# A change to a kernel

A Trainium2 kernel in Tile. Each change is traced through the code before it is run; then its result is given, and at the end why.

## The inputs

The reference program's inputs, by name, type and shape:

~~~text
L0_attn_x: float32 [1, 2048, 256]
L0_attn_W_qkv: float32 [256, 768]
L0_attn_W_o: float32 [256, 256]
L0_ffn_w_gate_up: float32 [2048, 256]
L0_ffn_w_proj: float32 [256, 1024]
L1_attn_Wq: float32 [256, 256]
L1_attn_bq: float32 [256]
L1_attn_Wk: float32 [256, 256]
L1_attn_bk: float32 [256]
L1_attn_Wv: float32 [256, 256]
L1_attn_bv: float32 [256]
L1_attn_Wo: float32 [256, 256]
L1_attn_bo: float32 [256]
L1_ffn_w_gate: float32 [256, 1024]
L1_ffn_w_up: float32 [256, 1024]
L1_ffn_w_down: float32 [1024, 256]
~~~

## The kernel

This version passes the check below. Parts that the changes do not touch are left out, as marked.

~~~python
# ... lines 1 to 5 stand in the diff
from concourse import mybir
from concourse._compat import with_exitstack
from concourse.masks import make_identity
F32 = mybir.dt.float32
BF16 = mybir.dt.bfloat16
AF = mybir.ActivationFunctionType
ALU = mybir.AluOpType
AX = mybir.AxisListType
PSUM = bass.MemoryType.PSUM
P = 128
S = 2048
E = 256
DC = E // P
H = 16
D = E // H
SLOT = 32
G = 4
F = 1024
FC = F // P
CH = 512
NCH = S // CH
T = CH // P
MASK = -1.0e30
RB = D
RM = D + 1
@with_exitstack
def macaron_kernel(ctx: ExitStack, tc: tile.TileContext, a, out):
    nc = tc.nc
    cpool = ctx.enter_context(tc.tile_pool(name="const", bufs=1))
    wpool = ctx.enter_context(tc.tile_pool(name="weights", bufs=1))
    xpool = ctx.enter_context(tc.tile_pool(name="x", bufs=1))
    ps2 = ctx.enter_context(tc.tile_pool(name="ps2", bufs=2, space=PSUM))
    ps3 = ctx.enter_context(tc.tile_pool(name="ps3", bufs=3, space=PSUM))
    ps1 = ctx.enter_context(tc.tile_pool(name="ps1", bufs=1, space=PSUM))
    def ps_pair(name):
        return ps2.tile([P, 2, CH], F32, tag="pair", name=name)
    def ps_one(name):
# ... lines 43 to 98 stand in the diff
        nc.scalar.activation(aw, wb, AF.Abs)
        sg = qp.tile([P, 512], BF16, tag="sg", name=f"sg{i}")
# ... lines 101 to 106 stand in the diff
        nc.vector.scalar_tensor_tensor(big, sc, 257.0 / 512.0, aw, ALU.mult, ALU.is_lt)
        q = qp.tile([P, 512], BF16, tag="q", name=f"q{i}")
        nc.vector.tensor_tensor(q, big, sg, ALU.mult)
        wh = qp.tile([P, 512], BF16, tag="wh", name=f"wh{i}")
        nc.vector.tensor_tensor(wh, q, sc, ALU.mult)
        df = qp.tile([P, 512], BF16, tag="df", name=f"df{i}")
        nc.vector.tensor_tensor(df, wh, wb, ALU.subtract)
# ... lines 114 to 185 stand in the diff
            for dc in range(DC):
                nc.tensor.matmul(
                    pg[:, half, :],
                    lhsT=wgu[:, dc, half * F + f * P : half * F + (f + 1) * P],
                    rhs=xn[:, dc, :],
                    start=dc == 0,
                    stop=dc == DC - 1,
                )
        return pg
    def down(h, w, dc, name):
        po = ps_one(f"po_{name}_{dc}")
        for f in range(FC):
            nc.tensor.matmul(
                po,
                lhsT=w[:, f, dc * P : (dc + 1) * P],
                rhs=h[:, f, :],
                start=f == 0,
# ... lines 203 to 286 stand in the diff
            va = [
                kv.tile([P, T, H * VW + SLOT - VW], F32, tag=f"va{c}", name=f"va{layer}_{c}")
                for c in range(NCH)
            ]
            qtok = [
# ... lines 292 to 308 stand in the diff
                nc.gpsimd.memset(qt[:, :, :, RM : RM + 1], 0.0)
                if layer == 0:
                    for t in range(T):
                        nc.gpsimd.tensor_copy(qt[:, t, :, RB], slope4)
                for t in range(T):
                    tt = c * T + t
                    kt = ktok[tt % 2]
                    def project(lo, hi):
                        pp = ps_one(f"pp{layer}_{tt}_{lo}")[:, 0 : hi - lo]
                        for dc in range(DC):
                            nc.tensor.matmul(
                                pp,
                                lhsT=xn[:, dc, t * P : (t + 1) * P],
                                rhs=wqkv[:, dc, lo:hi],
                                start=dc == 0,
                                stop=layer == 0 and dc == DC - 1,
                            )
                        if layer == 1:
                            nc.tensor.matmul(
                                pp,
                                lhsT=ones_m[0:1, :],
                                rhs=b_qkv[:, lo:hi],
# ... lines 331 to 334 left out
                    qk = project(0, 2 * E).rearrange("p (h d) -> p h d", d=D)
                    if layer == 0:
# ... lines 337 to 341 left out
                    else:
# ... lines 343 to 349 left out
                        turned = ap.tile([P, 2 * H, D], F32, tag="rs", bufs=1, name=f"rs{tt}")
# ... lines 351 to 364 left out
                    pv = project(2 * E, 3 * E)
                    nc.scalar.copy(
                        va[c][:, t, 0 : H * VW].rearrange("p (h d) -> p h d", d=VW)[:, :, 0:D],
                        pv.rearrange("p (h d) -> p h d", d=D),
                    )
                    yield
                    pt = ps_one(f"ptk{layer}_{tt}").rearrange("p (g s) -> p g s", g=G)
                    for g in range(G):
# ... lines 373 to 377 left out
                    nc.scalar.copy(kT[c][:, :, t * P : (t + 1) * P], pt)
                    yield
                    pt = ps_one(f"ptq{layer}_{tt}").rearrange("p (g s) -> p g s", g=G)
                    for g in range(G):
# ... lines 382 to 385 left out
                        )
                    nc.scalar.copy(qT[:, :, t * P : (t + 1) * P], pt)
                    yield
            mxs = {}
            def mx_unit(n, t, kc, slots):
                c, g = divmod(n, G)
                if n not in mxs:
# ... lines 393 to 398 stand in the diff
                    nc.tensor.matmul(
                        pq,
                        lhsT=qTs[c][r0 : r0 + SLOT, g, t * P : (t + 1) * P],
                        rhs=kT[kc][r0 : r0 + SLOT, g, 0:w],
                        start=True,
                        stop=True,
                    )
                    to = mx[:, t, hh, kc : kc + 1]
                    if kc < c:
                        nc.vector.tensor_reduce(to, pq, AX.X, ALU.max)
                    else:
                        junk = ap.tile(
                            [P, CH], BF16, tag="junk", bufs=1, name=f"jk{layer}_{n}_{t}_{hh}"
                        )
                        nc.vector.tensor_tensor_reduce(
                            out=junk[:, 0:w],
                            in0=pq,
                            in1=mask_w[:, CH - w : CH],
                            scale=1.0,
                            scalar=MASK,
                            op0=ALU.add,
                            op1=ALU.max,
                            accum_out=to,
                        )
            def mx_end(n):
                c, g = divmod(n, G)
# ... lines 425 to 430 left out
                if layer == 0:
                    nc.gpsimd.tensor_tensor(
                        qt[:, :, hs, RM],
                        neg,
                        base4[:, c, hs].unsqueeze(1).to_broadcast([P, T, 4]),
                        ALU.add,
# ... lines 437 to 440 left out
            def mx_turn(n):
                c, g = divmod(n, G)
                pt = ps_one(f"ptm{layer}_{n}")
                for t in range(T):
# ... lines 445 to 449 left out
                qM = ap.tile([P, CH], F32, tag="qM", bufs=3, name=f"qM{layer}_{n}")
                nc.scalar.copy(qM, pt)
                qMs[n] = qM
            def st_pair(n, kb, hp):
                c, g = divmod(n, G)
                kc, t = divmod(kb, T)
                lo = t * P if kc == c else 0
                ps = ps_pair(f"pst{layer}_{n}_{kb}_{hp}")
                for i in range(2):
                    r0 = (2 * hp + i) * SLOT
                    nc.tensor.matmul(
                        ps[:, i, lo:CH],
# ... lines 462 to 480 stand in the diff
                    for i in range(2):
                        h = 4 * g + 2 * hp + i
                        nc.scalar.activation(
                            pT[:, i, lo:CH],
                            ps[:, i, lo:CH],
                            AF.Exp,
                            bias=alibi[:, h, off : off + 1],
                            scale=0.25,
# ... lines 489 to 535 stand in the diff
                else:
# ... lines 537 to 542 stand in the diff
            mx_cum = []
            for n in range(NG):
                c = n // G
                mx_list += [(n, t, kc) for t in range(T) for kc in range(c + 1)]
                mx_cum.append(len(mx_list))
            at_list = []
            at_cum = []
            for n in range(NG):
                at_cum.append(len(at_list))
                at_list += [(n, kb) for kb in range((n // G + 1) * T)]
            knots = [max(a - LEAD, -1) + 1e-6 * n for n, a in enumerate(at_cum)]
            def target(i):
                if i >= knots[-1]:
                    return mx_cum[-1]
                return int(np.interp(i, knots, mx_cum))
            later = []
            now = [0]
            def at(steps, fn, *args):
                later.append((now[0] + steps, fn, args))
            def run_due(all_of=False):
                while True:
                    due = [x for x in later if all_of or x[0] <= now[0]]
                    if not due:
                        return
# ... lines 567 to 605 stand in the diff
                    mx_next((0, 1))
                if last:
                    av_part(*last, 0)
                pTs[0] = st_pair(n, kb, 0)
                if more > 0:
                    mx_next((2, 3))
# ... lines 612 to 666 stand in the diff
    rel = (p + P * (off - (NCH - 1) * T) - CH // 2).astype(f32)
# ... lines 668 to 682 stand in the diff
        "jcol": np.ascontiguousarray(np.arange(S, dtype=f32).reshape(S // P, P).T),
# ... lines 684 to 693 stand in the diff
    from concourse import mybir as _mybir
    from concourse.bass_utils import run_bass_kernel_spmd as _run
    v = {k: np.asarray(x) for k, x in inputs.items()}
    def grouped(w):
        return w.reshape(FC // 4, P, 4, -1).transpose(0, 2, 1, 3).reshape(F, -1)
    arrays = {
        "xT": v["L0_attn_x"][0].T,
# ... lines 701 to 707 stand in the diff
        "w_d1": grouped(v["L1_ffn_w_down"]),
        "w_qkv1": np.concatenate(
# ... lines 710 to 716 stand in the diff
    arrays = {f"in_{k}": np.ascontiguousarray(x) for k, x in arrays.items()}
    nc = _bacc.Bacc("TRN2", target_bir_lowering=False, num_devices=1)
    args = {
        k[3:]: nc.dram_tensor(k, x.shape, _mybir.dt.from_np(x.dtype), kind="ExternalInput").ap()
        for k, x in arrays.items()
    }
    out = nc.dram_tensor("out_dram", (E, S), F32, kind="ExternalOutput").ap()
# ... lines 724 to 726 left out
    return np.ascontiguousarray(r.results[0]["out_dram"].T)[None]
~~~

## The check

Each version is built for the chip and then run in the instruction-level simulator with its race detector on. The run must end, and the outputs must be finite and agree with the reference within bounds. A version can fail by a data race, a semaphore race, a deadlock, NaN or inf, wrong values, a read of memory that it has not written, or a refusal by the build. The simulator fills memory that was never written with NaN and refuses most reads of bytes that still belong to an earlier tile. Tile gives a tile its slot at its first write; tiles of one tag take their slots in the order in which the code first writes them, while other ready work may be reordered; a deadlock over slots is found when the kernel is built.

## Change 1, to the kernel above

~~~diff
--- before.py
+++ after.py
@@ -1,5 +1,5 @@
+from collections import deque
 from contextlib import ExitStack
-import ml_dtypes
 import numpy as np
 import concourse.bass as bass
 import concourse.tile as tile
@@ -43,56 +43,71 @@
         return ps3.tile([P, CH], F32, tag="one", name=name)
     def ps_acc(name):
         return ps1.tile([P, CH], F32, tag="acc", name=name)
-    xs = []
-    for c in range(NCH):
-        x = xpool.tile([P, DC, CH], F32, tag=f"x{c}", name=f"x{c}")
-        nc.sync.dma_start(
-            out=x, in_=a["xT"][:, c * CH : (c + 1) * CH].rearrange("(dc p) s -> p dc s", p=P)
+    ctx.enter_context(
+        tc.manual_schedule(
+            engines={
+                mybir.EngineType.PE,
+                mybir.EngineType.Activation,
+                mybir.EngineType.DVE,
+                mybir.EngineType.Pool,
+            }
         )
-        xs.append(x)
+    )
+    xs = [xpool.tile([P, DC, CH], F32, tag=f"x{c}", name=f"x{c}") for c in range(NCH)]
+    xns = [xpool.tile([P, DC, CH], F32, tag=f"xn{c}", name=f"xn{c}") for c in range(NCH)]
+    def load_x(c, engine):
+        engine.dma_start(
+            out=xs[c], in_=a["xT"][:, c * CH : (c + 1) * CH].rearrange("(dc p) s -> p dc s", p=P)
+        )
     ident = cpool.tile([P, P], F32, name="ident")
     make_identity(nc, ident)
-    mask_w = cpool.tile([P, CH], F32, name="mask_w")
+    mask_w = cpool.tile([P, CH], BF16, name="mask_w")
     nc.gpsimd.memset(mask_w, 0.0)
     nc.gpsimd.affine_select(
         out=mask_w[:, CH - P : CH], in_=mask_w[:, CH - P : CH], compare_op=ALU.is_ge, fill=MASK,
         base=0, pattern=[[-1, P]], channel_multiplier=1,
     )
+    half_m = cpool.tile([P, P], BF16, name="half_m")
+    nc.vector.memset(half_m, 0.0)
+    nc.vector.memset(half_m[0:64, 0:64], 1.0)
+    nc.vector.memset(half_m[64:128, 64:128], 1.0)
     mean_m = cpool.tile([P, P], F32, name="mean_m")
     nc.vector.memset(mean_m, 1.0 / E)
     ones_m = cpool.tile([P, P], F32, name="ones_m")
     nc.vector.memset(ones_m, 1.0)
-    half_m = cpool.tile([P, P], BF16, name="half_m")
-    nc.vector.memset(half_m, 0.0)
-    nc.vector.memset(half_m[0:64, 0:64], 1.0)
-    nc.vector.memset(half_m[64:128, 64:128], 1.0)
     eps_ln = cpool.tile([P, 1], F32, name="eps_ln")
     nc.vector.memset(eps_ln, 1e-5)
     eps_rms = cpool.tile([P, 1], F32, name="eps_rms")
-    nc.vector.memset(eps_rms, float(np.finfo(np.float32).eps))
-    den_m = cpool.tile([P, P], F32, name="den_m")
-    nc.sync.dma_start(out=den_m, in_=a["den_m"])
-    key_of = cpool.tile([P, P // SLOT, P], BF16, name="key_of")
-    nc.sync.dma_start(out=key_of, in_=a["key_of"])
-    after = cpool.tile([P, P // SLOT, P], BF16, name="after")
-    nc.sync.dma_start(out=after, in_=a["after"])
-    slope4 = cpool.tile([P, H], F32, name="slope4")
-    nc.sync.dma_start(out=slope4, in_=a["slope4"])
-    base4 = cpool.tile([P, NCH, H], F32, name="base4")
-    nc.sync.dma_start(out=base4, in_=a["base4"])
-    alibi = cpool.tile([P, H, T * NCH], F32, name="alibi")
-    nc.sync.dma_start(out=alibi, in_=a["alibi"])
-    jcol = cpool.tile([P, S // P], F32, name="jcol")
-    nc.sync.dma_start(out=jcol, in_=a["jcol"])
-    cos_t = cpool.tile([P, S // P, D], F32, name="cos_t")
-    nc.sync.dma_start(out=cos_t, in_=a["cos"])
-    sin_t = cpool.tile([P, S // P, D], F32, name="sin_t")
-    nc.sync.dma_start(out=sin_t, in_=a["sin"])
+    nc.vector.memset(eps_rms, 4 * float(np.finfo(np.float32).eps))
+    lpool = ctx.enter_context(tc.tile_pool(name="ln", bufs=1))
     ffn0_scope = ExitStack()
     w0pool = ffn0_scope.enter_context(tc.tile_pool(name="weights0", bufs=1, side="right"))
     wgu0 = w0pool.tile([P, DC, 2 * F], F32, name="wgu0")
     wp0 = w0pool.tile([P, FC, E], F32, name="wp0")
-    def quantize(raw, dst, qp, i):
+    slope4 = w0pool.tile([P, H], F32, name="slope4")
+    base4 = w0pool.tile([P, NCH, H], F32, name="base4")
+    alibi = w0pool.tile([P, H, T * NCH], F32, name="alibi")
+    jcol = w0pool.tile([P, S // P], F32, name="jcol")
+    raw_scope = ExitStack()
+    rp = raw_scope.enter_context(tc.tile_pool(name="quant_raw", bufs=6))
+    qp = raw_scope.enter_context(tc.tile_pool(name="quant", bufs=3))
+    def quantize(i):
+        if i < 4 * DC:
+            n, dc = (0, 2, 1, 3)[i // DC], i % DC
+            raw = rp.tile([P, 512], F32, tag="raw", name=f"raw{i}")
+            nc.sync.dma_start(
+                out=raw, in_=a["w_gu0"][dc * P : (dc + 1) * P, n * 512 : (n + 1) * 512]
+            )
+            dst = wgu0[:, dc, n * 512 : (n + 1) * 512]
+        else:
+            n = i - 4 * DC
+            raw = rp.tile([P, 2, E], F32, tag="raw", name=f"raw{i}")
+            nc.sync.dma_start(
+                out=raw,
+                in_=a["w_p0"][n * 2 * P : (n + 1) * 2 * P, :].rearrange("(fc p) d -> p fc d", p=P),
+            )
+            raw = raw.rearrange("p f d -> p (f d)")
+            dst = wp0[:, 2 * n : 2 * n + 2, :].rearrange("p f d -> p (f d)")
         wb = qp.tile([P, 512], BF16, tag="wb", name=f"wb{i}")
         nc.vector.tensor_copy(wb, raw)
         aw = qp.tile([P, 512], BF16, tag="aw", name=f"aw{i}")
@@ -101,6 +116,7 @@
         nc.scalar.activation(sg, wb, AF.Sign)
         ps = ps_one(f"psq{i}")
         nc.tensor.matmul(ps, lhsT=half_m, rhs=aw, start=True, stop=True)
+        yield
         sc = qp.tile([P, 512], BF16, tag="sc", name=f"sc{i}")
         nc.vector.tensor_scalar(sc, ps, 1.0 / 64.0, 1e-8, ALU.mult, ALU.max)
         big = qp.tile([P, 512], BF16, tag="big", name=f"big{i}")
@@ -114,72 +130,49 @@
         wq = qp.tile([P, 512], BF16, tag="wq", name=f"wq{i}")
         nc.vector.tensor_tensor(wq, wb, df, ALU.add)
         nc.scalar.copy(dst, wq)
-    with tc.tile_pool(name="quant_raw", bufs=4) as rp, tc.tile_pool(name="quant", bufs=2) as qp:
-        i = 0
-        for n in range(2 * F // 512):
-            for dc in range(DC):
-                raw = rp.tile([P, 512], F32, tag="raw", name=f"rawg{dc}{n}")
-                nc.sync.dma_start(
-                    out=raw, in_=a["w_gu0"][dc * P : (dc + 1) * P, n * 512 : (n + 1) * 512]
-                )
-                quantize(raw, wgu0[:, dc, n * 512 : (n + 1) * 512], qp, i)
-                i += 1
-        for n in range(FC // 2):
-            raw = rp.tile([P, 2, E], F32, tag="raw", name=f"rawp{n}")
-            nc.sync.dma_start(
-                out=raw,
-                in_=a["w_p0"][n * 2 * P : (n + 1) * 2 * P, :].rearrange("(fc p) d -> p fc d", p=P),
-            )
-            quantize(
-                raw.rearrange("p f d -> p (f d)"),
-                wp0[:, 2 * n : 2 * n + 2, :].rearrange("p f d -> p (f d)"),
-                qp,
-                i,
-            )
-            i += 1
+        yield
     def load_attn(layer):
         wqkv = wpool.tile([P, DC, 3 * E], F32, tag="wqkv", name=f"wqkv{layer}")
-        nc.scalar.dma_start(
-            out=wqkv, in_=a[f"w_qkv{layer}"].rearrange("(dc p) f -> p dc f", p=P)
-        )
-        wo = wpool.tile([P, G, E], F32, tag="wo", name=f"wo{layer}")
-        nc.scalar.dma_start(out=wo, in_=a[f"w_o{layer}"].rearrange("(g p) d -> p g d", p=P))
+        nc.sync.dma_start(out=wqkv, in_=a[f"w_qkv{layer}"].rearrange("(dc p) f -> p dc f", p=P))
+        wo = wpool.tile([P, G // 2, E], F32, tag="wo", name=f"wo{layer}")
+        nc.sync.dma_start(out=wo, in_=a[f"w_o{layer}"].rearrange("(q p) d -> p q d", p=P))
         return wqkv, wo
-    attn_w = {0: load_attn(0)}
-    b_qkv = wpool.tile([1, 3 * E], F32, name="b_qkv")
-    nc.gpsimd.dma_start(out=b_qkv, in_=a["b_qkv1"])
-    b_o = wpool.tile([P, DC], F32, name="b_o")
-    nc.gpsimd.dma_start(out=b_o, in_=a["b_o1"])
-    def layernorm_pieces(c, lp, name, bufs=1):
-        x = xs[c]
-        pm = ps_one(f"pm_{name}")
-        for dc in range(DC):
-            nc.tensor.matmul(pm, lhsT=mean_m, rhs=x[:, dc, :], start=dc == 0, stop=dc == DC - 1)
-        xc = lp.tile([P, DC, CH], F32, tag="xc", bufs=bufs, name=f"xc_{name}")
-        nc.vector.tensor_tensor(
-            xc, x, pm.unsqueeze(1).to_broadcast([P, DC, CH]), ALU.subtract
-        )
-        xn = lp.tile([P, DC, CH], F32, tag="xn", bufs=bufs, name=f"xn_{name}")
-        nc.scalar.activation(xn, xc, AF.Square)
-        yield
-        pv = ps_one(f"pv_{name}")
-        for dc in range(DC):
-            nc.tensor.matmul(pv, lhsT=mean_m, rhs=xn[:, dc, :], start=dc == 0, stop=dc == DC - 1)
-        sd = lp.tile([P, CH], F32, tag="sd", bufs=bufs, name=f"sd_{name}")
-        nc.scalar.activation(sd, pv, AF.Sqrt, bias=eps_ln)
-        nc.vector.reciprocal(sd, sd)
-        nc.vector.tensor_tensor(
-            xn, xc, sd.unsqueeze(1).to_broadcast([P, DC, CH]), ALU.mult
-        )
-        yield
-        return xn
-    def layernorm(c, lp, name):
-        pieces = layernorm_pieces(c, lp, name, bufs=2)
-        while True:
-            try:
-                next(pieces)
-            except StopIteration as end:
-                return end.value
+    background = deque()
+    held = deque()
+    pending = [0] * NCH
+    def pull():
+        if background and next(background[0], "end") == "end":
+            background.popleft()
+    def ready(c):
+        while pending[c]:
+            pull()
+    def layernorm(c, name):
+        pending[c] += 1
+        def pieces():
+            x, xn = xs[c], xns[c]
+            s = lpool.tile([P, CH], F32, tag="s", bufs=2, name=f"s_{name}")
+            nc.gpsimd.tensor_tensor(s, x[:, 0, :], x[:, 1, :], ALU.add)
+            yield
+            pm = ps_one(f"pm_{name}")
+            nc.tensor.matmul(pm, lhsT=mean_m, rhs=s, start=True, stop=True)
+            xc = lpool.tile([P, DC, CH], F32, tag="xc", name=f"xc_{name}")
+            nc.vector.tensor_tensor(
+                xc, x, pm.unsqueeze(1).to_broadcast([P, DC, CH]), ALU.subtract
+            )
+            nc.scalar.activation(xn, xc, AF.Square)
+            v = lpool.tile([P, CH], F32, tag="s", bufs=2, name=f"v_{name}")
+            nc.gpsimd.tensor_tensor(v, xn[:, 0, :], xn[:, 1, :], ALU.add)
+            yield
+            pv = ps_one(f"pv_{name}")
+            nc.tensor.matmul(pv, lhsT=mean_m, rhs=v, start=True, stop=True)
+            sd = lpool.tile([P, CH], F32, tag="s", bufs=2, name=f"sd_{name}")
+            nc.scalar.activation(sd, pv, AF.Sqrt, bias=eps_ln)
+            nc.vector.reciprocal(sd, sd)
+            yield
+            nc.vector.tensor_tensor(xn, xc, sd.unsqueeze(1).to_broadcast([P, DC, CH]), ALU.mult)
+            pending[c] -= 1
+            yield
+        return pieces()
     def gate_up(xn, wgu, f, name):
         pg = ps_pair(f"pg_{name}")
         for half in range(2):
@@ -203,84 +196,141 @@
                 stop=f == FC - 1,
             )
         return po
-    def ffn0(c, lp, hp, name):
-        xn = layernorm(c, lp, name)
-        h = hp.tile([P, FC, CH], F32, tag="h", name=f"h_{name}")
-        pss = ps_acc(f"pss_{name}")
+    def member(xn, wgu, f, to, hp, name):
+        pg = gate_up(xn, wgu, f, f"{name}_{f}")
+        sl = hp.tile([P, CH], F32, tag="sl", bufs=2, name=f"sl_{name}_{f}")
+        nc.scalar.activation(sl, pg[:, 0, :], AF.Silu)
+        nc.vector.tensor_tensor(to, sl, pg[:, 1, :], ALU.mult)
+    def steps0(c, h, hp, name):
+        ss = hp.tile([P, CH], F32, tag="ss", bufs=2, name=f"ss_{name}")
         for f in range(FC):
-            pg = gate_up(xn, wgu0, f, f"{name}_{f}")
-            sl = hp.tile([P, CH], F32, tag="sl", bufs=3, name=f"sl_{name}_{f}")
-            nc.scalar.activation(sl, pg[:, 0, :], AF.Silu)
-            nc.vector.tensor_tensor(h[:, f, :], sl, pg[:, 1, :], ALU.mult)
-            sq = hp.tile([P, CH], F32, tag="sq", bufs=3, name=f"sq_{name}_{f}")
-            nc.gpsimd.tensor_tensor(sq, h[:, f, :], h[:, f, :], ALU.mult)
-            nc.tensor.matmul(pss, lhsT=ones_m, rhs=sq, start=f == 0, stop=f == FC - 1)
-        inv = hp.tile([P, CH], F32, tag="inv", bufs=2, name=f"inv_{name}")
-        nc.scalar.activation(inv, pss, AF.Sqrt, bias=eps_rms, scale=1.0 / F)
+            member(xns[c], wgu0, f, h[:, f, :], hp, name)
+            if f == 0:
+                nc.gpsimd.tensor_tensor(ss, h[:, f, :], h[:, f, :], ALU.mult)
+            else:
+                sq = hp.tile([P, CH], F32, tag="sq", bufs=2, name=f"sq_{name}_{f}")
+                nc.scalar.activation(sq, h[:, f, :], AF.Square)
+                nc.gpsimd.tensor_tensor(ss, ss, sq, ALU.add)
+            yield
+        return ss
+    def tail0(c, h, ss, hp, name):
+        pss = ps_one(f"pss_{name}")
+        nc.tensor.matmul(pss, lhsT=ones_m, rhs=ss, start=True, stop=True)
+        inv = hp.tile([P, CH], F32, tag="inv", name=f"inv_{name}")
+        nc.scalar.activation(inv, pss, AF.Sqrt, bias=eps_rms, scale=4.0 / F)
         nc.vector.reciprocal(inv, inv)
+        yield
         for dc in range(DC):
             po = down(h, wp0, dc, name)
             y = hp.tile([P, CH], F32, tag="y", bufs=2, name=f"y_{name}_{dc}")
             nc.vector.tensor_tensor(y, po, inv, ALU.mult)
-            nc.vector.scalar_tensor_tensor(
-                xs[c][:, dc, :], y, 0.5, xs[c][:, dc, :], ALU.mult, ALU.add
-            )
-    def ffn1(c, lp, hp, name):
-        wgu1, wd1 = w1
-        xn = layernorm(c, lp, name)
-        h = hp.tile([P, FC, CH], F32, tag="h", name=f"h_{name}")
+            nc.gpsimd.tensor_tensor(xs[c][:, dc, :], y, xs[c][:, dc, :], ALU.add)
+            yield
+    def steps1(c, h, hp, name, sparse):
         for q in range(FC // 4):
             hr = hp.tile([P, 4, CH], F32, tag="hr", bufs=2, name=f"hr_{name}_{q}")
             for r in range(4):
-                pg = gate_up(xn, wgu1, 4 * q + r, f"{name}_{q}{r}")
-                sl = hp.tile([P, CH], F32, tag="sl", bufs=3, name=f"sl_{name}_{q}{r}")
-                nc.scalar.activation(sl, pg[:, 0, :], AF.Silu)
-                nc.vector.tensor_tensor(hr[:, r, :], sl, pg[:, 1, :], ALU.mult)
-            ab = hp.tile([P, 4, CH], F32, tag="ab", bufs=2, name=f"ab_{name}_{q}")
-            nc.scalar.activation(ab, hr, AF.Abs)
-            ge = hp.tile([P, 6, CH], BF16, tag="ge", bufs=2, name=f"ge_{name}_{q}")
-            at = 0
-            for m in range(3):
-                n = 3 - m
-                nc.vector.tensor_tensor(
-                    ge[:, at : at + n, :],
-                    ab[:, m : m + 1, :].to_broadcast([P, n, CH]),
-                    ab[:, m + 1 : 4, :],
-                    ALU.is_ge,
-                )
-                at += n
-            ct = hp.tile([P, 4, CH], BF16, tag="ct", bufs=2, name=f"ct_{name}_{q}")
-            nc.vector.tensor_tensor(ct[:, 0, :], ge[:, 0, :], ge[:, 1, :], ALU.add)
-            nc.vector.tensor_tensor(ct[:, 0, :], ct[:, 0, :], ge[:, 2, :], ALU.add)
-            nc.vector.tensor_tensor(ct[:, 1, :], ge[:, 0, :], ge[:, 3, :], ALU.subtract)
-            nc.vector.tensor_tensor(ct[:, 1, :], ct[:, 1, :], ge[:, 4, :], ALU.subtract)
-            nc.vector.tensor_tensor(ct[:, 2:4, :], ge[:, 1:3, :], ge[:, 3:5, :], ALU.add)
-            nc.vector.tensor_tensor(ct[:, 2, :], ct[:, 2, :], ge[:, 5, :], ALU.subtract)
-            nc.vector.tensor_tensor(ct[:, 3, :], ct[:, 3, :], ge[:, 5, :], ALU.add)
-            for r, (bound, op) in enumerate(
-                ((2.0, ALU.is_ge), (-1.0, ALU.is_le), (0.0, ALU.is_le), (1.0, ALU.is_le))
-            ):
-                nc.vector.scalar_tensor_tensor(
-                    h[:, 4 * q + r, :], ct[:, r, :], bound, hr[:, r, :], op, ALU.mult
-                )
+                member(xns[c], w1[0], 4 * q + r, hr[:, r, :], hp, name)
+                if r == 3:
+                    sparse.append(sparsify(h[:, 4 * q : 4 * q + 4, :], hr, hp, f"{name}_{q}"))
+                yield
+    def sparsify(h, hr, hp, name):
+        ab = hp.tile([P, 4, CH], F32, tag="ab", bufs=1, name=f"ab_{name}")
+        nc.scalar.activation(ab, hr, AF.Abs)
+        ge = hp.tile([P, 6, CH], BF16, tag="ge", bufs=2, name=f"ge_{name}")
+        at = 0
+        for m in range(3):
+            n = 3 - m
+            nc.vector.tensor_tensor(
+                ge[:, at : at + n, :],
+                ab[:, m : m + 1, :].to_broadcast([P, n, CH]),
+                ab[:, m + 1 : 4, :],
+                ALU.is_ge,
+            )
+            at += n
+            if m == 0:
+                yield
+        ct = hp.tile([P, 4, CH], BF16, tag="ct", bufs=2, name=f"ct_{name}")
+        nc.gpsimd.tensor_tensor(ct[:, 0, :], ge[:, 0, :], ge[:, 1, :], ALU.add)
+        nc.gpsimd.tensor_tensor(ct[:, 0, :], ct[:, 0, :], ge[:, 2, :], ALU.add)
+        nc.gpsimd.tensor_tensor(ct[:, 1, :], ge[:, 0, :], ge[:, 3, :], ALU.subtract)
+        nc.gpsimd.tensor_tensor(ct[:, 1, :], ct[:, 1, :], ge[:, 4, :], ALU.subtract)
+        yield
+        nc.vector.tensor_tensor(ct[:, 2:4, :], ge[:, 1:3, :], ge[:, 3:5, :], ALU.add)
+        nc.vector.tensor_tensor(ct[:, 2, :], ct[:, 2, :], ge[:, 5, :], ALU.subtract)
+        nc.vector.tensor_tensor(ct[:, 3, :], ct[:, 3, :], ge[:, 5, :], ALU.add)
+        bounds = ((2.0, ALU.is_ge), (-1.0, ALU.is_le), (0.0, ALU.is_le), (1.0, ALU.is_le))
+        for r in (2, 3, 0, 1):
+            bound, op = bounds[r]
+            nc.vector.scalar_tensor_tensor(h[:, r, :], ct[:, r, :], bound, hr[:, r, :], op, ALU.mult)
+            if r == 3:
+                yield
+        yield
+    def tail1(c, h, name):
+        yield
         for dc in range(DC):
-            po = down(h, wd1, dc, name)
+            po = down(h, w1[1], dc, name)
             nc.vector.scalar_tensor_tensor(
                 xs[c][:, dc, :], po, 0.5, xs[c][:, dc, :], ALU.mult, ALU.add
             )
-    def attention(layer):
+            yield
+    def feed_forwards(stages):
+        with tc.tile_pool(name=f"ffn_{stages[0][1]}", bufs=1) as hp:
+            tail = None
+            for s, (kind, stage) in enumerate(stages):
+                when = (0, 1, 3) if kind == 0 else (0, 2, 4)
+                for c in range(NCH):
+                    ready(c)
+                    name = f"{stage}_{c}"
+                    h = hp.tile([P, FC, CH], F32, tag="h", bufs=2, name=f"h_{name}")
+                    sparse = deque()
+                    if kind == 0:
+                        work = steps0(c, h, hp, name)
+                    else:
+                        work = steps1(c, h, hp, name, sparse)
+                    for f in range(FC):
+                        next(work)
+                        if tail:
+                            if f in tail[0]:
+                                next(tail[1])
+                            if f == tail[0][-1]:
+                                tail[2]()
+                                tail = None
+                        for k in range(2):
+                            if sparse and next(sparse[0], "end") == "end":
+                                sparse.popleft()
+                        if quants:
+                            for k in range(2):
+                                next(quants[0])
+                            quants.popleft()
+                        pull()
+                        if len(background) > 1 and not sparse:
+                            pull()
+                    if kind == 0:
+                        try:
+                            next(work)
+                        except StopIteration as end:
+                            rest = tail0(c, h, end.value, hp, name)
+                    else:
+                        rest = tail1(c, h, name)
+                    for p in sparse:
+                        for _ in p:
+                            pass
+                    def done(c=c, s=s):
+                        if s == len(stages) - 1:
+                            ending(c, stages[s][1])
+                        else:
+                            background.append(layernorm(c, f"{stages[s + 1][1]}_{c}"))
+                    tail = (when, rest, done)
+            for _ in tail[1]:
+                pass
+            tail[2]()
+    def attention(layer, following):
         wqkv, wo = attn_w[layer]
         VW = D + 1
-        engines = {
-            mybir.EngineType.PE,
-            mybir.EngineType.Activation,
-            mybir.EngineType.DVE,
-            mybir.EngineType.Pool,
-        }
         with ExitStack() as st:
             kv = st.enter_context(tc.tile_pool(name=f"kv{layer}", bufs=1))
             ap = st.enter_context(tc.tile_pool(name=f"at{layer}", bufs=2))
-            st.enter_context(tc.manual_schedule(engines=engines))
             kT = [
                 kv.tile([P, G, CH], F32, tag=f"kT{c}", name=f"kT{layer}_{c}") for c in range(NCH)
             ]
@@ -292,17 +342,19 @@
                 kv.tile([P, T, H, SLOT], F32, tag=f"qt{i}", name=f"qt{layer}_{i}") for i in range(2)
             ]
             ktok = [kv.tile([P, H, SLOT], F32, tag=f"kt{i}", name=f"kt{layer}_{i}") for i in range(2)]
-            for c in range(NCH):
-                nc.gpsimd.memset(va[c], 1.0)
             for i in range(2):
                 nc.gpsimd.memset(qtok[i], 0.0)
                 nc.gpsimd.memset(ktok[i], 0.0)
                 nc.gpsimd.memset(ktok[i][:, :, RM : RM + 1], 1.0)
+            for c in range(NCH):
+                nc.gpsimd.memset(va[c], 1.0)
+            acc = ps_acc(f"pav{layer}")
             qTs = {}
             qMs = {}
-            yTs = {}
+            zts = {}
+            zs = {}
             def prep(c):
-                xn = yield from layernorm_pieces(c, ap, f"a{layer}_{c}")
+                xn = xns[c]
                 qt = qtok[c % 2]
                 qT = ap.tile([P, G, CH], F32, tag="qT", bufs=2, name=f"qT{layer}_{c}")
                 qTs[c] = qT
@@ -393,6 +445,7 @@
                     mxs[n] = ap.tile([P, T, 4, NCH], F32, tag="mx", name=f"mx{layer}_{n}")
                 mx = mxs[n]
                 w = (t + 1) * P if kc == c else CH
+                pqs = []
                 for hh in slots:
                     r0 = hh * SLOT
                     pq = ps_one(f"pq{layer}_{n}_{t}_{kc}_{hh}")[:, 0:w]
@@ -462,19 +515,8 @@
                         lhsT=kT[kc][r0 : r0 + SLOT, g, t * P : (t + 1) * P],
                         rhs=qMs[n][r0 : r0 + SLOT, lo:CH],
                         start=True,
-                        stop=kc < c,
+                        stop=True,
                     )
-                if kc == c:
-                    for j in range(P // SLOT):
-                        for i in range(2):
-                            r0 = (2 * hp + i) * SLOT
-                            nc.tensor.matmul(
-                                ps[:, i, lo : lo + (j + 1) * SLOT],
-                                lhsT=key_of[r0 : r0 + SLOT, j, :],
-                                rhs=after[r0 : r0 + SLOT, j, 0 : (j + 1) * SLOT],
-                                start=False,
-                                stop=j == P // SLOT - 1,
-                            )
                 pT = ap.tile([P, 2, CH], F32, tag="pT", bufs=5, name=f"pT{layer}_{n}_{kb}_{hp}")
                 if layer == 0:
                     off = kb - c * T + (NCH - 1) * T
@@ -489,47 +531,68 @@
                         )
                 else:
                     nc.scalar.activation(pT[:, :, lo:CH], ps[:, :, lo:CH], AF.Exp, scale=0.25)
+                if kc == c:
+                    nc.gpsimd.affine_select(
+                        out=pT[:, :, lo : lo + P],
+                        in_=pT[:, :, lo : lo + P],
+                        compare_op=ALU.is_ge,
+                        fill=0.0,
+                        base=0,
+                        pattern=[[0, 2], [1, P]],
+                        channel_multiplier=-1,
+                    )
                 return pT
-            def av_part(n, kb, pTs, acc, part):
+            def av_part(n, kb, pTs, part):
                 c, g = divmod(n, G)
                 kc, t = divmod(kb, T)
                 lo = t * P if kc == c else 0
                 mid = (lo + CH) // 2 if CH - lo > CH // 2 else CH
                 a, b = ((lo, mid), (mid, CH))[part]
-                if a == b:
-                    return
-                for hh in range(4):
-                    v0 = (4 * g + hh) * VW
-                    nc.tensor.matmul(
-                        acc[hh * SLOT : (hh + 1) * SLOT, a:b],
-                        lhsT=va[kc][:, t, v0 : v0 + SLOT],
-                        rhs=pTs[hh // 2][:, hh % 2, a:b],
-                        start=kb == 0 and part == 0,
-                        stop=kb == (c + 1) * T - 1,
-                        skip_group_check=True,
+                if a < b:
+                    for hh in range(4):
+                        v0 = (4 * g + hh) * VW
+                        nc.tensor.matmul(
+                            acc[hh * SLOT : (hh + 1) * SLOT, a:b],
+                            lhsT=va[kc][:, t, v0 : v0 + SLOT],
+                            rhs=pTs[hh // 2][:, hh % 2, a:b],
+                            start=kb == 0 and part == 0,
+                            stop=kb == (c + 1) * T - 1,
+                            skip_group_check=True,
+                        )
+                if part == 0 and kc == c:
+                    divide(n, t)
+            def divide(n, t):
+                c, g = divmod(n, G)
+                q, r = divmod(g, 2)
+                if (c, q) not in zts:
+                    zts[c, q] = ap.tile(
+                        [P, CH // SLOT, SLOT], F32, tag="zt", name=f"zt{layer}_{c}_{q}"
                     )
-            def sums_end(n, acc):
-                y = ap.tile([P, CH], F32, tag="y", name=f"y{layer}_{n}")
-                nc.scalar.copy(y, acc)
-                return y
-            def divide(n, y):
-                c, g = divmod(n, G)
-                if g == 0:
-                    yTs[c] = ap.tile([P, G, CH], F32, tag="yT", bufs=1, name=f"yT{layer}_{c}")
-                pden = ps_one(f"pden{layer}_{n}")
-                nc.tensor.matmul(pden, lhsT=den_m, rhs=y, start=True, stop=True)
-                rd = ap.tile([P, CH], F32, tag="rd", bufs=1, name=f"rd{layer}_{n}")
-                nc.vector.reciprocal(rd, pden)
-                nc.gpsimd.tensor_tensor(yTs[c][:, g, :], y, rd, ALU.mult)
+                yt = ap.tile([P, P // SLOT, SLOT], F32, tag="yt", bufs=3, name=f"yt{layer}_{n}_{t}")
+                nc.vector.transpose(
+                    yt.rearrange("p b s -> p (b s)"), acc[:, t * P : (t + 1) * P]
+                )
+                rd = ap.tile([P, P // SLOT], F32, tag="rd", bufs=3, name=f"rd{layer}_{n}_{t}")
+                nc.vector.reciprocal(rd, yt[:, :, D])
+                nc.gpsimd.tensor_tensor(
+                    zts[c, q][:, t * T : (t + 1) * T, r * D : (r + 1) * D],
+                    yt[:, :, 0:D],
+                    rd.unsqueeze(2).to_broadcast([P, P // SLOT, D]),
+                    ALU.mult,
+                )
+            def turn_back(c, q):
+                if q == 0:
+                    zs[c] = ap.tile([P, G // 2, CH], F32, tag="z", bufs=1, name=f"z{layer}_{c}")
+                nc.vector.transpose(zs[c][:, q, :], zts.pop((c, q)).rearrange("p b s -> p (b s)"))
             def output(c, dc):
                 po = ps_one(f"pwo{layer}_{c}_{dc}")
-                for g in range(G):
+                for q in range(G // 2):
                     nc.tensor.matmul(
                         po,
-                        lhsT=wo[:, g, dc * P : (dc + 1) * P],
-                        rhs=yTs[c][:, g, :],
-                        start=g == 0,
-                        stop=g == G - 1,
+                        lhsT=wo[:, q, dc * P : (dc + 1) * P],
+                        rhs=zs[c][:, q, :],
+                        start=q == 0,
+                        stop=q == G // 2 - 1,
                     )
                 if layer == 0:
                     nc.vector.tensor_tensor(xs[c][:, dc, :], po, xs[c][:, dc, :], ALU.add)
@@ -537,6 +600,8 @@
                     nc.vector.scalar_tensor_tensor(
                         xs[c][:, dc, :], po, b_o[:, dc : dc + 1], xs[c][:, dc, :], ALU.add, ALU.add
                     )
+                if dc == DC - 1:
+                    (held if c else background).append(layernorm(c, f"{following}_{c}"))
             NG = NCH * G
             LEAD = 3
             mx_list = []
@@ -567,39 +632,45 @@
                     later.remove(due[0])
                     due[0][1](*due[0][2])
             prepared = {}
-            def pull(c, k):
-                for _ in range(k):
-                    if c < NCH and c in prepared:
-                        if next(prepared[c], "end") == "end":
-                            del prepared[c]
-                            return
+            def drain(c):
+                while c in prepared:
+                    if next(prepared[c], "end") == "end":
+                        del prepared[c]
             pos = [0]
             def mx_next(slots):
                 n, t, kc = mx_list[pos[0]]
-                while n // G in prepared:
-                    pull(n // G, 1)
+                drain(n // G)
                 mx_unit(n, t, kc, slots)
                 if 3 in slots:
                     pos[0] += 1
                     if pos[0] == mx_cum[n]:
                         mx_end(n)
                         at(1, mx_turn, n)
+            ready(0)
             prepared[0] = prep(0)
-            pull(0, 1000)
+            drain(0)
             while pos[0] < target(-1):
                 mx_next((0, 1, 2, 3))
+                pull()
                 now[0] += 1
                 run_due()
-            acc = None
             last = None
+            def turned(n):
+                if n % 2 == 1:
+                    c, q = divmod(n // 2, G // 2)
+                    at(2, turn_back, c, q)
+                    if q == G // 2 - 1:
+                        for dc in range(DC):
+                            at(3 + dc, output, c, dc)
             for i, (n, kb) in enumerate(at_list):
                 c, g = divmod(n, G)
                 if g == 0 and kb == 0 and c + 1 < NCH:
+                    ready(c + 1)
                     prepared[c + 1] = prep(c + 1)
                 if n not in qMs:
                     run_due(all_of=True)
                 more = target(i) - pos[0]
-                rate = -(-18 // (3 * (c + 1) * T))
+                rate = -(-16 // (3 * (c + 1) * T))
                 pTs = [None, None]
                 pTs[1] = st_pair(n, kb, 1)
                 if more > 0:
@@ -612,55 +683,70 @@
                 if last:
                     av_part(*last, 1)
                     if last[0] != n:
-                        at(1, divide, last[0], sums_end(last[0], last[3]))
-                        if last[0] % G == G - 1:
-                            for dc in range(DC):
-                                at(3 + dc, output, last[0] // G, dc)
+                        turned(last[0])
                 for _ in range(more - 1):
                     mx_next((0, 1, 2, 3))
                 run_due()
-                pull(c + 1, rate)
-                if kb == 0:
-                    acc = ps_acc(f"pav{layer}_{n}")
-                last = (n, kb, pTs, acc)
+                for _ in range(rate):
+                    if c + 1 in prepared and next(prepared[c + 1], "end") == "end":
+                        del prepared[c + 1]
+                if c + 1 not in prepared:
+                    pull()
+                last = (n, kb, pTs)
                 now[0] += 1
             av_part(*last, 0)
             av_part(*last, 1)
-            divide(last[0], sums_end(last[0], last[3]))
+            turned(last[0])
             run_due(all_of=True)
-            for dc in range(DC):
-                output(NCH - 1, dc)
-    def feed_forward(one, name):
-        with tc.tile_pool(name=f"ln_{name}", bufs=2) as lp, tc.tile_pool(
-            name=f"h_{name}", bufs=2
-        ) as hp:
-            for c in range(NCH):
-                one(c, lp, hp, f"{name}_{c}")
-    feed_forward(ffn0, "f0")
-    attention(0)
+            background.extend(held)
+            held.clear()
+    def ending(c, stage):
+        if stage == "f3":
+            nc.sync.dma_start(
+                out=out[:, c * CH : (c + 1) * CH].rearrange("(dc p) s -> p dc s", p=P), in_=xs[c]
+            )
+        else:
+            background.append(layernorm(c, f"after_{stage}_{c}"))
+    load_x(0, nc.scalar)
+    first = layernorm(0, "f0_0")
+    quants = deque(quantize(i) for i in range(6 * DC))
+    for k in range(4):
+        q = quants.popleft()
+        next(q)
+        next(first)
+        next(q)
+    for c in range(1, NCH):
+        load_x(c, nc.scalar)
+        background.append(layernorm(c, f"f0_{c}"))
+    for t, k in (
+        (slope4, "slope4"), (base4, "base4"), (alibi, "alibi"), (jcol, "jcol"),
+    ):
+        nc.gpsimd.dma_start(out=t, in_=a[k])
+    attn_w = {0: load_attn(0)}
+    w1 = None
+    feed_forwards([(0, "f0")])
+    raw_scope.close()
+    attention(0, "f1")
     attn_w[1] = load_attn(1)
     w1pool = ctx.enter_context(tc.tile_pool(name="weights1", bufs=1))
     wgu1 = w1pool.tile([P, DC, 2 * F], F32, name="wgu1")
-    nc.gpsimd.dma_start(out=wgu1, in_=a["w_gu1"].rearrange("(dc p) f -> p dc f", p=P))
+    nc.sync.dma_start(out=wgu1, in_=a["w_gu1"].rearrange("(dc p) f -> p dc f", p=P))
     wd1 = w1pool.tile([P, FC, E], F32, name="wd1")
-    nc.gpsimd.dma_start(out=wd1, in_=a["w_d1"].rearrange("(fc p) d -> p fc d", p=P))
+    nc.sync.dma_start(out=wd1, in_=a["w_d1"].rearrange("(fc p) d -> p fc d", p=P))
     w1 = (wgu1, wd1)
-    feed_forward(ffn0, "f1")
+    cos_t = w1pool.tile([P, S // P, D], F32, name="cos_t")
+    sin_t = w1pool.tile([P, S // P, D], F32, name="sin_t")
+    b_qkv = w1pool.tile([1, 3 * E], F32, name="b_qkv")
+    b_o = w1pool.tile([P, DC], F32, name="b_o")
+    for t, k in ((cos_t, "cos"), (sin_t, "sin"), (b_qkv, "b_qkv1"), (b_o, "b_o1")):
+        nc.sync.dma_start(out=t, in_=a[k])
+    feed_forwards([(0, "f1"), (1, "f2")])
     ffn0_scope.close()
-    feed_forward(ffn1, "f2")
-    attention(1)
-    feed_forward(ffn1, "f3")
-    for c in range(NCH):
-        nc.sync.dma_start(
-            out=out[:, c * CH : (c + 1) * CH].rearrange("(dc p) s -> p dc s", p=P), in_=xs[c]
-        )
+    attention(1, "f3")
+    feed_forwards([(1, "f3")])
 def _constants():
     f32 = np.float32
-    bf16 = ml_dtypes.bfloat16
     slopes = (2.0 ** (-8.0 / np.arange(1, H + 1))).astype(f32)
-    den = np.zeros((P, P), f32)
-    for r in range(P):
-        den[r // SLOT * SLOT + D, r] = 1.0
     base = (np.arange(NCH) * CH + CH // 2).astype(f32)
     p = np.arange(P)[:, None, None]
     off = np.arange(T * NCH)[None, None, :]
@@ -668,15 +754,9 @@
     theta = np.power(10000.0, -(np.arange(0, D, 2) / D)).astype(f32).repeat(2)
     angles = np.arange(S, dtype=f32)[:, None] * theta[None, :]
     sign = np.tile(np.array([-1.0, 1.0], f32), D // 2)
-    key = np.arange(P)[:, None] % SLOT + SLOT * np.arange(P // SLOT)[None, :]
-    key_of = (key[:, :, None] == np.arange(P)).astype(bf16)
-    after = np.where(key[:, :, None] > np.arange(P), f32(MASK), f32(0)).astype(bf16)
     def by_tile(v):
         return np.ascontiguousarray(v.reshape(S // P, P, D).transpose(1, 0, 2))
     return {
-        "den_m": den,
-        "key_of": key_of,
-        "after": after,
         "slope4": np.tile(4 * slopes, (P, 1)),
         "base4": np.tile((4 * slopes)[None, :] * base[:, None], (P, 1, 1)),
         "alibi": np.ascontiguousarray(slopes[None, :, None] * rel),
@@ -684,10 +764,8 @@
         "cos": by_tile(np.cos(angles)),
         "sin": by_tile(np.sin(angles) * sign),
     }
-def _slots(w):
-    out = np.zeros((H, SLOT, w.shape[1]), w.dtype)
-    out[:, :D] = w.reshape(H, D, -1)
-    return out.reshape(H * SLOT, -1)
+def _pairs(w):
+    return w.reshape(G // 2, 2, 4, D, -1).transpose(0, 2, 1, 3, 4).reshape(H * D, -1)
 def kernel(**inputs):
     import concourse.bacc as _bacc
     import concourse.tile as _tile
@@ -701,7 +779,7 @@
         "w_gu0": v["L0_ffn_w_gate_up"].T,
         "w_p0": v["L0_ffn_w_proj"].T,
         "w_qkv0": v["L0_attn_W_qkv"],
-        "w_o0": _slots(v["L0_attn_W_o"]),
+        "w_o0": _pairs(v["L0_attn_W_o"]),
         "w_gu1": np.concatenate(
             [grouped(v["L1_ffn_w_gate"].T).T, grouped(v["L1_ffn_w_up"].T).T], axis=1
         ),
@@ -710,7 +788,7 @@
             [v["L1_attn_Wq"].T, v["L1_attn_Wk"].T, v["L1_attn_Wv"].T], axis=1
         ),
         "b_qkv1": np.concatenate([v["L1_attn_bq"], v["L1_attn_bk"], v["L1_attn_bv"]])[None, :],
-        "w_o1": _slots(v["L1_attn_Wo"].T),
+        "w_o1": _pairs(v["L1_attn_Wo"].T),
         "b_o1": v["L1_attn_bo"].reshape(DC, P).T,
     }
     arrays.update(_constants())
~~~

### Trace

1. The diff, hunk by hunk.
   - Imports: `deque` comes in and `ml_dtypes` goes.
   - Setup: `manual_schedule` covers PE, Activation, DVE and Pool for the whole kernel. `xns` is one persistent tile per chunk. `mask_w` becomes BF16. `eps_rms` is multiplied by 4. `den_m`, `key_of` and `after` go, and the layer-0 tables move to `w0pool`.
   - `quantize` becomes a generator with two yields (raw 6 slots, quant 3). `load_attn` moves to sync, and `wo` has two row groups.
   - `layernorm` becomes a background generator with tags `s` (2) and `xc` (1).
   - The FFNs become `steps0/tail0`, `steps1/sparsify/tail1` and `feed_forwards`.
   - Attention: one `acc` per layer; the causal mask is applied after Exp by `affine_select`; division goes through `nc.vector.transpose`; `turn_back`, `output` and the scheduling calls change.
   - Top level: load order, stage calls and `_pairs`.

2. Weight order in f0. `(0, 2, 1, 3)[i // DC]` makes items 0..3 the column groups n=0 and n=2, which are gate and up for f=0..3. The opening loop finishes these four. Trips f=0..3 of chunk 0 finish items 4..7 (n=1, 3), issued before f=4 reads them. Trips f=4..7 finish items 8..11, which are `wp0`. `down` first reads `wp0` in chunk 0's tail, which runs in chunk 1's trips. Two `next` calls per item match the two yields, so every weight is written before it is read.

3. Is `xns[0]` complete after the opening loop? `first` gets four `next` calls. The pieces are the sum, mean and square, variance and reciprocal, then the final multiply, which runs `pending[c] -= 1` before its yield. `ready(0)` therefore does not spin.

4. Can `ready(c)` spin for ever elsewhere? It needs pending entries to sit in `background`. In attention, `output` puts chunks 1..3 in `held`, raising `pending[c]` for an old chunk, while the loop waits on `ready(c + 1)`, whose LN is in `background`. `background.extend(held)` precedes the next `feed_forwards`. Inside that function `done` for chunk c runs at the last entry of `when`, one chunk later. Chunk 3 of f1 is finished in chunk 0 of f2, before `ready(3)`.

5. Tails. `tail0` has three yields for `(0, 1, 3)` and `tail1` has three for `(0, 2, 4)`. Both have written `xs` by the third. The ninth `next(work)` in kind 0 raises StopIteration carrying `ss`. The factor 0.5 moved into `scale=4.0 / F` with 4·eps: sqrt(4·mean + 4·eps) is twice the rms, so the plain add in `tail0` is right.

6. Slots under fixed order. `h` has 2: h(c) is last read at f=4 at the latest of chunk c+1, before h(c+2) is written. `hr` has 2: a `sparsify` started at f=3 takes two steps per trip and ends at f=5. The one started at f=7 is drained after the loop, before `hr` is reused. For PSUM, `one` has 3 banks: a quantize tile spans one yield and overlaps at most one `pm` or `pv`, then its readers are issued. Pair 2·2, one 3 and acc 1 make 8 banks. Each slot wait points to instructions earlier in the program, so no cycle forms.

7. SBUF in f1/f2, bytes per partition: constants about 2880, weights 8192, x and xn 32768, ln 8192, w0 25984, w1 29728. The FFN pool is h 32768, sl/ss/sq/y 16384, inv 2048, hr 16384, ab 8192, ge 12288, ct 8192, or 96256. The total is about 204000 against about 212992 usable, leaving some 9 KB.

8. Is a column block of `acc` complete when `divide(n, t)` reads it? On the diagonal, `lo` is 0, 128, 256, 384 and part 0 ends at 256, 320, 512, 512, so it always covers block t. Later kb start at higher columns. `stop` comes only at the last kb; the Trainium skill's PSUM page allows a synchronised read in mid-group. DVE and PE share the bank here, and Tile serializes two engines on one bank within one tensor.

9. Does the next group's `start` spoil the reads? `start=kb == 0 and part == 0` clears bits over each written quadrant's bank. `divide(n, 3)` was issued in the preceding trip's `av_part(*last, 0)`, and reuse of the same tile makes the write wait. Part 1 then finds clear bits and overwrites, as that page states. The four `hh` outputs are four quadrants, each with its own start.

10. Transposes. 32×32 blocks give `yt[32hh+i, b, s] = acc[32hh+s, 128t+32b+i]`. Column D is the ones column of `va`, hence the denominator. `zts` receives index 4t+b and columns 16r+d. `turn_back` yields partition 32hh+16r+d. `_pairs` orders rows (q, hh, r, d), which matches with g=2q+r. Both halves r of each `zts` are written before `turned` fires on odd n, so all 32 columns exist.

11. `zt` has 2 slots. In chunk 0, `turned(1)` schedules `turn_back(0,0)` two steps on; the third `zt` is first written in chunk 1, well later. At the end `turned(15)` and `run_due(all_of=True)` issue `turn_back(3,1)`, then both outputs in list order.

12. Causal mask: `pattern=[[0, 2], [1, P]]` with `channel_multiplier=-1` keeps query − key ≥ 0. The operand is SBUF, so Pool may access it.

13. Does Exp overflow before the mask? In layer 0 head 15 has slope 2^-0.5 = 0.707. For the first query of a diagonal tile, key 127 lies about 89.8 above the query's own position term, while the maximum is causal only. Float32 Exp overflows near 88.7, so some discarded entries of `pT` probably become inf. `fill=0.0` selects over exactly those keys, and `av_part` reads `pT` only after the select. The infinity reaches no matmul if the select is a true replacement. What the simulator does with a transient infinity is not shown.

14. Moved tables: `slope4`, `base4` and `alibi` are used under `layer == 0`, before `ffn0_scope.close()`. The lines that use `jcol` and `cos_t` are left out.

15. Weighing: order, slots, space and index maps close. The riskiest access is the unmasked Exp in step 13, closed for the data by `fill=0.0`. The early read of `acc` is closed by part 0 covering block t. A pass is expected; a fault over infinity on the way is the main alternative.

Verdict before the run: it passes the check (chance of passing: 66 in 100).

### Result

The version produced NaN or inf.

~~~text
NonfiniteError: dt.float32@pst0_3_0_1_1862_set+512:[[1024, 128], [1, 512]]_acted has 2 nonfinite elements, 0.0030517578125%
~~~

## Why change 1 failed

Another version passed the same check. Against the failing version (the hunks that bear on the fault; one other is left out):

~~~diff
--- before.py
+++ after.py
@@ -88,6 +89,8 @@
     base4 = w0pool.tile([P, NCH, H], F32, name="base4")
     alibi = w0pool.tile([P, H, T * NCH], F32, name="alibi")
     jcol = w0pool.tile([P, S // P], F32, name="jcol")
+    block_of = w0pool.tile([P, P], BF16, name="block_of")
+    later_block = w0pool.tile([P, P], BF16, name="later_block")
     raw_scope = ExitStack()
     rp = raw_scope.enter_context(tc.tile_pool(name="quant_raw", bufs=6))
     qp = raw_scope.enter_context(tc.tile_pool(name="quant", bufs=3))
@@ -515,8 +518,23 @@
                         lhsT=kT[kc][r0 : r0 + SLOT, g, t * P : (t + 1) * P],
                         rhs=qMs[n][r0 : r0 + SLOT, lo:CH],
                         start=True,
-                        stop=True,
+                        stop=not (layer == 0 and kc == c),
                     )
+                return ps
+            def exp_pair(n, kb, hp, ps):
+                c, g = divmod(n, G)
+                kc, t = divmod(kb, T)
+                lo = t * P if kc == c else 0
+                if layer == 0 and kc == c:
+                    for i in range(2):
+                        r0 = (2 * hp + i) * SLOT
+                        nc.tensor.matmul(
+                            ps[:, i, lo : lo + P],
+                            lhsT=block_of[r0 : r0 + SLOT, :],
+                            rhs=later_block[r0 : r0 + SLOT, :],
+                            start=False,
+                            stop=True,
+                        )
                 pT = ap.tile([P, 2, CH], F32, tag="pT", bufs=5, name=f"pT{layer}_{n}_{kb}_{hp}")
                 if layer == 0:
                     off = kb - c * T + (NCH - 1) * T
@@ -672,14 +690,16 @@
                 more = target(i) - pos[0]
                 rate = -(-16 // (3 * (c + 1) * T))
                 pTs = [None, None]
-                pTs[1] = st_pair(n, kb, 1)
+                ps = st_pair(n, kb, 1)
                 if more > 0:
                     mx_next((0, 1))
+                pTs[1] = exp_pair(n, kb, 1, ps)
                 if last:
                     av_part(*last, 0)
-                pTs[0] = st_pair(n, kb, 0)
+                ps = st_pair(n, kb, 0)
                 if more > 0:
                     mx_next((2, 3))
+                pTs[0] = exp_pair(n, kb, 0, ps)
                 if last:
                     av_part(*last, 1)
                     if last[0] != n:
@@ -720,6 +740,7 @@
         background.append(layernorm(c, f"f0_{c}"))
     for t, k in (
         (slope4, "slope4"), (base4, "base4"), (alibi, "alibi"), (jcol, "jcol"),
+        (block_of, "block_of"), (later_block, "later_block"),
     ):
         nc.gpsimd.dma_start(out=t, in_=a[k])
     attn_w = {0: load_attn(0)}
@@ -754,9 +775,15 @@
     theta = np.power(10000.0, -(np.arange(0, D, 2) / D)).astype(f32).repeat(2)
     angles = np.arange(S, dtype=f32)[:, None] * theta[None, :]
     sign = np.tile(np.array([-1.0, 1.0], f32), D // 2)
+    b = np.arange(P)[:, None] % SLOT
+    block = np.arange(P)[None, :] // SLOT
+    block_of = (b == block).astype(ml_dtypes.bfloat16)
+    later_block = np.where((b > block) & (b < P // SLOT), f32(MASK), f32(0))
     def by_tile(v):
         return np.ascontiguousarray(v.reshape(S // P, P, D).transpose(1, 0, 2))
     return {
+        "block_of": block_of,
+        "later_block": later_block.astype(ml_dtypes.bfloat16),
         "slope4": np.tile(4 * slopes, (P, 1)),
         "base4": np.tile((4 * slopes)[None, :] * base[:, None], (P, 1, 1)),
         "alibi": np.ascontiguousarray(slopes[None, :, None] * rel),
~~~

The name `pst0_3_0_1` decodes as layer 0, n=3 (c=0, g=3), kb=0, hp=1. Offset 512 is i=1, so h = 4·3+2·1+1 = 15, on a diagonal tile with lo=0. Its slope is 2^(-8/16) = 0.707.

Change 1 removed the `key_of`/`after` matmuls, which had added MASK in PSUM before Exp. `affine_select` acts only afterwards. The maximum subtracted is causal, so for query 0 key 127 lies 127·0.707 = 89.8 higher and keys at distance 126 lie 89.1 higher, before the score difference. Float32 Exp overflows near 88.7. Two of 128·512 = 65536 elements is the printed 0.0030517578125%. Which two is likely among these pairs.

The deciding rule comes from the message, read with the check's unrestricted "NaN or inf": a nonfinite ACTIVATE result fails, even if overwritten later.

In the repair, `exp_pair` adds `block_of`ᵀ·`later_block`, which is MASK where the key's 32-block is later than the query's; `stop=not (layer == 0 and kc == c)` keeps the group open. The largest unmasked lead is then 31·0.707 = 21.9, and `affine_select` clears the rest. That cures the overflow.

On a chip (not run), `fill=0.0` would likely discard the infinities before `av_part`. Harm is unsettled.

The trace in hindsight. Step 13 went wrong. It computed the 89.8 against 88.7 and the head correctly, then closed on "The infinity reaches no matmul if the select is a true replacement". That asks whether the output stays finite. The message shows that the simulator refuses a nonfinite value on the way as well. Step 13's "What the simulator does with a transient infinity is not shown" was true of the text, but the check lists "NaN or inf" as a failure without limiting it to outputs, so that doubt should have weighed against a pass.

Carrying the same sum to the neighbours would have firmed up the overflow: the leads at distances 126 and 127 (89.1 and 89.8) both exceed 88.7, giving three query-key pairs in head 15 of each diagonal tile before score differences, so an overflow was near certain. Step 15 then ranked a pass above it.

Step 12 is right about the sign and the operand of the select, and steps 1 and 13 noted that it stands after Exp. The space sum of step 7 recounts to 204000, and the column ends in step 8 recount correctly. No second fault was named.

To carry over. When a causal mask moves from before Exp to after it while the subtracted maximum stays causal, compute the largest masked exponent (slope times tile distance, plus scores) against the overflow limit. Under a check that forbids infinity on the way, a later fill does not excuse it.
